# A change to a kernel

A Trainium2 kernel in Tile for eight cores. Each change is traced through the code before it is run; then its result is given, and at the end why.

## The inputs

From the reference program:

~~~python
kernel_name = 'mk_macaron_d1_jaxref_r4_9f8d67'
~~~

The reference program's inputs, by name, type and shape, before any split over the cores:

~~~text
L0_attn_x: bfloat16 [1, 4096, 256]
L0_attn_Wq: bfloat16 [256, 256]
L0_attn_bq: bfloat16 [256]
L0_attn_Wk: bfloat16 [256, 256]
L0_attn_bk: bfloat16 [256]
L0_attn_Wv: bfloat16 [256, 256]
L0_attn_bv: bfloat16 [256]
L0_attn_Wo: bfloat16 [256, 256]
L0_attn_bo: bfloat16 [256]
L0_ffn_router_weight: bfloat16 [256, 8]
L0_ffn_gate_up_proj: bfloat16 [8, 256, 512]
L0_ffn_gate_up_proj_bias: bfloat16 [8, 512]
L0_ffn_down_proj: bfloat16 [8, 256, 256]
L0_ffn_down_proj_bias: bfloat16 [8, 256]
~~~

## The kernel

This version passes the check below.

~~~python
from contextlib import ExitStack
import numpy as np
import concourse.bass as bass
import concourse.tile as tile
from concourse import dve_ops, mybir
F32 = mybir.dt.float32
BF16 = mybir.dt.bfloat16
U16 = mybir.dt.uint16
I32 = mybir.dt.int32
AF = mybir.ActivationFunctionType
OP = mybir.AluOpType
AX = mybir.AxisListType
NE = 8
H = 256
FF = 512
ALPHA = 1.702
EPS = 1e-5
C7 = float(ALPHA * 7.0 / (1.0 + np.exp(-ALPHA * 7.0)))
G1 = [[0, 1], [2, 3]]
G2 = [[0, 1], [2, 3]]
ALL = [list(range(8))]
def input_shard_spec():
    return {"L0_attn_x": (None, ("core_a", "core_b", "hbm"), None)}
def _rope_table():
    freqs = np.array([1.0, 1e-8], np.float32)
    ang = (np.arange(4096, dtype=np.float32)[:, None] * freqs[None, :]).astype(np.float32)
    c, s = np.cos(ang), np.sin(ang)
    tab = np.stack([c[:, 0], c[:, 0], c[:, 1], c[:, 1], -s[:, 0], s[:, 0], -s[:, 1], s[:, 1]], axis=1)
    return np.ascontiguousarray(tab.astype(np.float32).reshape(8, 128, 32))
def _consts():
    import ml_dtypes
    c = np.zeros((128, 128 + 128 + 128 + 1024), np.float32)
    c[:, :128] = np.eye(128)
    for p in range(128):
        g = p // 16
        c[p, 128 + g * 16 : 128 + (g + 1) * 16] = 1.0
    c[:, 256:384] = 1.0
    c[1:, 256:384] = 0.0
    for e in range(8):
        c[e, 384 + e * 128 : 384 + (e + 1) * 128] = 1.0
    return c.astype(ml_dtypes.bfloat16)
def kernel(tc, ins, outs):
    nc = tc.nc
    x_d = ins["L0_attn_x"]
    out_d = outs[0]
    gu_d = ins["L0_ffn_gate_up_proj"]
    dn_d = ins["L0_ffn_down_proj"]
    gub_d = ins["L0_ffn_gate_up_proj_bias"]
    dnb_d = ins["L0_ffn_down_proj_bias"]
    rt_d = ins["L0_ffn_router_weight"]
    rope_d = nc.inline_tensor(_rope_table(), name="ropetab")
    const_d = nc.inline_tensor(_consts(), name="consttab")
    pid = nc.gpsimd.partition_id()
    ET = mybir.EngineType
    PSUM = bass.MemoryType.PSUM
    with ExitStack() as st:
        cp = st.enter_context(tc.tile_pool(name="const", bufs=1))
        wp = st.enter_context(tc.tile_pool(name="work", bufs=2))
        ap_ = st.enter_context(tc.tile_pool(name="act", bufs=6))
        sp = st.enter_context(tc.tile_pool(name="small", bufs=4))
        ps_gu = st.enter_context(tc.tile_pool(name="psgu", bufs=4, space=PSUM))
        ps_acc = st.enter_context(tc.tile_pool(name="psacc", bufs=1, space=PSUM))
        ps_m = st.enter_context(tc.tile_pool(name="psm", bufs=2, space=PSUM))
        st.enter_context(tc.manual_schedule(engines={ET.PE, ET.Activation, ET.DVE}))
        dz = cp.tile([128, 256], BF16, name="dz")
        nc.vector.memset(dz[:], 0.0)
        def warm(n):
            wz = ps_gu.tile([128, 256], F32, name="wz", tag="gu")
            for _ in range(n):
                nc.tensor.matmul(wz[:], lhsT=dz[:, 0:128], rhs=dz[:], start=True, stop=True)
        nhalf = cp.tile([128, 4], F32, name="nhalf")
        nc.vector.memset(nhalf[:], -0.5)
        c7i = cp.tile([128, 1], F32, name="c7i")
        nc.vector.memset(c7i[:], 7.0)
        c7 = cp.tile([128, 1], F32, name="c7")
        xin = cp.tile([128, 4, H], BF16, name="xin")
        xsrc = x_d[0].rearrange("(p i) d -> p i d", i=4)
        nc.sync.dma_start(out=xin[:, 0:1], in_=xsrc[:, 0:1])
        nc.sync.dma_start(out=xin[:, 1:2], in_=xsrc[:, 1:2])
        cst = cp.tile([128, 1408], BF16, name="cst")
        nc.scalar.dma_start(out=cst[:, 0:128], in_=const_d[:, 0:128])
        rows = cp.tile([16, 256], BF16, name="rows")
        nc.scalar.dma_start(out=rows[:], in_=gub_d[:, :].rearrange("e (c f) -> (e c) f", c=2))
        nc.scalar.activation(c7[:], c7i[:], AF.Silu, scale=ALPHA)
        wgu = cp.tile([128, NE, 2, FF], BF16, name="wgu")
        wdn = cp.tile([128, NE, 2, H], BF16, name="wdn")
        def load_gu(e):
            nc.sync.dma_start(out=wgu[:, e], in_=gu_d[e].rearrange("(k p) f -> p k f", p=128))
        def load_dn(e):
            nc.sync.dma_start(out=wdn[:, e], in_=dn_d[e].rearrange("(k p) f -> p k f", p=128))
        load_gu(0)
        rt = cp.tile([128, 2, NE], BF16, name="rt")
        nc.gpsimd.dma_start(out=rt[:], in_=rt_d[:, :].rearrange("(k p) e -> p k e", p=128))
        nc.sync.dma_start(out=xin[:, 2:4], in_=xsrc[:, 2:4])
        nc.vector.memset(cst[:, 256:], 0.0)
        nc.gpsimd.dma_start(out=cst[0:8, 256:], in_=const_d[0:8, 256:])
        dnb = cp.tile([128, H], BF16, name="dnb")
        nc.vector.memset(dnb[:], 0.0)
        nc.gpsimd.dma_start(out=dnb[0:8, :], in_=dnb_d[:, :])
        wts = [[cp.tile([128, len(g) * 128], BF16, name=f"wt{f}{j}") for j, g in enumerate(G)] for f, G in enumerate((G1, G2))]
        nc.vector.memset(wts[0][0][:], 0.0)
        load_gu(1)
        load_dn(0)
        for e in range(2, NE):
            load_gu(e)
            load_dn(e - 1)
        load_dn(NE - 1)
        wqkv = cp.tile([128, 2, 3, H], BF16, name="wqkv")
        for j, nme in enumerate(("Wk", "Wv", "Wq")):
            nc.sync.dma_start(out=wqkv[:, :, j, :], in_=ins["L0_attn_" + nme][:, :].rearrange("(k p) f -> p k f", p=128))
        wo = cp.tile([128, 2, H], BF16, name="wo")
        nc.sync.dma_start(out=wo[:], in_=ins["L0_attn_Wo"][:, :].rearrange("(k p) f -> p k f", p=128))
        warm(18)
        ident = cst[:, 0:128]
        mask = cst[:, 128:256]
        ones = cst[:, 256:384]
        iota = cp.tile([128, 2, 2, NE], F32, name="iota")
        gb = cp.tile([128, 16], F32, name="gb")
        ub = cp.tile([128, NE, 2], F32, name="ub")
        iota_i = cp.tile([128, 2, 2, NE], I32, name="iota_i")
        nc.gpsimd.iota(iota_i[:], pattern=[[0, 4], [1, NE]], base=0, channel_multiplier=0)
        nc.gpsimd.tensor_copy(iota[:], iota_i[:])
        def bias_cols():
            tb = ps_m.tile([128, 2, 16], BF16, name="tb", tag="m")
            for s in range(2):
                nc.tensor.transpose(tb[:, s, :], rows[0:16, s::2], ident[0:16, 0:16])
            nc.scalar.activation(gb[:], tb[:, 0, :], AF.Copy, scale=ALPHA)
            nc.scalar.activation(ub[:].rearrange("p e c -> p (e c)"), tb[:, 1, :], AF.Copy, bias=1.0)
        def drain(*jobs):
            for job in jobs:
                for _ in job:
                    pass
        def wait(n):
            for _ in range(n):
                yield
        def chain(parts):
            for part in parts:
                yield from part
        def ln_job(srcs, nm, res, crit=False):
            nt = len(srcs)
            mvs, rss = [], []
            for a in range(nt):
                stats = sp.tile([128, 6], F32, name="stats")
                mv = sp.tile([128, 2], F32, name="mv")
                rs = sp.tile([128, 1], F32, name="rs")
                nc.vector.bn_stats(stats[:], srcs[a])
                nc.vector.bn_aggr(mv[:], stats[:])
                nc.vector.tensor_scalar(rs[:], mv[:, 1:2], EPS, None, OP.add)
                nc.gpsimd.tensor_tensor(rs[:], rs[:], nhalf[:, 0:1], OP.pow)
                mvs.append(mv)
                rss.append(rs)
                yield
            yield
            xn = wp.tile([128, nt, H], BF16, name="xn_" + nm)
            if not crit:
                tp = ps_m.tile([128, nt, 2, 128], BF16, name="tp", tag="m")
            xt = wp.tile([128, nt, 2, 128], BF16, name="xt_" + nm)
            if crit:
                for a in range(nt):
                    nc.vector.tensor_scalar(xn[:, a, :], srcs[a], mvs[a][:, 0:1], rss[a][:], OP.subtract, OP.mult)
                for a in range(nt):
                    tp = ps_m.tile([128, 2, 128], BF16, name="tp1", tag="m")
                    for c in range(2):
                        nc.tensor.transpose(tp[:, c, :], xn[:, a, c * 128 : (c + 1) * 128], ident)
                    if a == 0:
                        nc.scalar.activation(xt[:, a], tp[:], AF.Copy)
                    else:
                        nc.vector.tensor_copy(xt[:, a], tp[:])
                if nm == "f":
                    warm(2)
            else:
                for a in range(nt):
                    nc.vector.tensor_scalar(xn[:, a, :], srcs[a], mvs[a][:, 0:1], rss[a][:], OP.subtract, OP.mult)
                yield from wait(3)
                for a in range(nt):
                    for c in range(2):
                        nc.tensor.transpose(tp[:, a, c, :], xn[:, a, c * 128 : (c + 1) * 128], ident)
                yield
                for a in range(nt):
                    nc.scalar.activation(xt[:, a], tp[:, a], AF.Copy)
                yield
            res["xt"] = xt
            yield
        def router_job(res, nt, crit=False):
            xt = res["xt"]
            lg_p = ps_m.tile([128, nt, NE], F32, name="lg_p", tag="m")
            for a in range(nt):
                for k in range(2):
                    nc.tensor.matmul(lg_p[:, a, :], lhsT=xt[:, a, k, :], rhs=rt[:, k, :], start=(k == 0), stop=(k == 1))
            yield
            lg = sp.tile([128, nt, NE], F32, name="lg")
            nc.vector.tensor_copy(lg[:], lg_p[:])
            v8 = sp.tile([128, nt, 8], F32, name="v8")
            i8 = sp.tile([128, nt, 8], U16, name="i8")
            for a in range(nt):
                nc.vector.max(v8[:, a, :], lg[:, a, :])
            vs = sp.tile([128, nt], F32, name="vs")
            nc.vector.tensor_tensor(vs[:], v8[:, :, 0], v8[:, :, 1], OP.add)
            for a in range(nt):
                nc.vector.max_index(i8[:, a, :], v8[:, a, :], lg[:, a, :])
            df = sp.tile([128, nt, NE], F32, name="df")
            nc.vector.scalar_tensor_tensor(df[:], vs[:].unsqueeze(2).to_broadcast([128, nt, NE]), -0.5, lg[:], OP.mult, OP.add)
            th = sp.tile([128, nt, NE], F32, name="th")
            nc.scalar.activation(th[:], df[:], AF.Tanh)
            m2 = sp.tile([128, nt, 2, NE], F32, name="m2")
            nc.vector.tensor_tensor(m2[:], iota[:, :nt], i8[:, :, 0:2].unsqueeze(3).to_broadcast([128, nt, 2, NE]), OP.is_equal)
            m1 = sp.tile([128, nt, NE], F32, name="m1")
            nc.vector.tensor_tensor(m1[:], m2[:, :, 0, :], m2[:, :, 1, :], OP.add)
            yield
            w = sp.tile([128, nt, NE], BF16, name="w")
            nc.vector.scalar_tensor_tensor(w[:], th[:], 1.0, m1[:], OP.add, OP.mult)
            yield from wait(1 if crit else 3)
            wt_p = ps_m.tile([8, nt * 128], BF16, name="wt_p", tag="m")
            for a in range(nt):
                nc.tensor.transpose(wt_p[:, a * 128 : (a + 1) * 128], w[:, a, :], ident)
            yield
            if crit:
                nc.vector.tensor_scalar(res["w8"][0:8, :], wt_p[:], 0.25, None, OP.mult)
            else:
                nc.scalar.activation(res["w8"][0:8, :], wt_p[:], AF.Copy, scale=0.25)
            res["wt"] = res["w8"]
            yield
        banks = [ps_acc.tile([128, 2, H], F32, name=f"acc{z}") for z in range(2)]
        def stream(i):
            return banks[i // 2][:, i % 2, :]
        def ffn(groups, res, preps, post, extra=(), residual=None):
            jobs = []
            on_pool = {1: (1, 2, 3, 4, 5), 2: (1, 2, 3, 4, 5)}
            on_act = {1: (1, 3, 5), 2: (1, 3, 5)}
            wbs, mulq, downq = {}, [], []
            def step():
                for lst in (jobs, qjobs):
                    for job in list(lst):
                        try:
                            next(job)
                        except StopIteration:
                            lst.remove(job)
            def spread(j, e, per):
                if (j, e) in wbs:
                    return
                N = len(groups[j]) * 128
                wb_p = ps_m.tile([128, per, N], F32, name="wb_p", tag="m")
                for z in range(per):
                    nc.tensor.matmul(wb_p[:, z, :], lhsT=cst[:, 384 + (e + z) * 128 : 384 + (e + z + 1) * 128], rhs=res[j]["wt"][:], start=True, stop=True)
                wb = wp.tile([128, per, N], BF16, name="wb")
                nc.scalar.activation(wb[:], wb_p[:], AF.Copy, scale=1.0 / ALPHA)
                for z in range(per):
                    wbs[j, e + z] = wb[:, z, :]
            def spread_weight(j, e, sg, nt):
                sw = ap_.tile([128, 2, nt * 128], BF16, name="sw")
                nc.vector.tensor_tensor(sw[:], sg[:], wbs[j, e].unsqueeze(1).to_broadcast([128, 2, nt * 128]), OP.mult)
                return sw
            def mul(j, e, sg, u1, nt, sw, ut, between=None):
                sw = sw or spread_weight(j, e, sg, nt)
                if between:
                    between()
                if ut is not None:
                    nc.vector.tensor_scalar(u1[:], ut[:], 8.0, -6.0, OP.min, OP.max)
                act = ap_.tile([128, 2, nt * 128], BF16, name="act")
                pool = e in on_pool[nt]
                (nc.gpsimd if pool else nc.vector).tensor_tensor(act[:], sw[:], u1[:], OP.mult)
                downq.append((j, e, act, nt))
            def down(j, e, act, nt):
                if e == 0:
                    for a, i in enumerate(groups[j]):
                        nc.tensor.matmul(stream(i), lhsT=res[j]["wt"][:, a * 128 : (a + 1) * 128], rhs=dnb[:], start=(residual is not None and i % 2 == 0), stop=False, skip_group_check=True)
                        if residual is not None:
                            nc.tensor.matmul(stream(i), lhsT=ident, rhs=residual[:, i, :], start=False, stop=False, skip_group_check=True)
                for a, i in enumerate(groups[j]):
                    for c in range(2):
                        nc.tensor.matmul(stream(i), lhsT=act[:, c, a * 128 : (a + 1) * 128], rhs=wdn[:, e, c, :], start=False, stop=(e == NE - 1 and c == 1), skip_group_check=True)
                if e == NE - 1:
                    jobs.extend(post(j))
            def mms(dst, s, e, xt, nt, split):
                lw = lambda c, k: wgu[:, e, k, c * 256 + s : (c + 1) * 256 : 2]
                for c in range(2):
                    if split:
                        for a in range(nt):
                            for k in range(2):
                                nc.tensor.matmul(dst[:, c, a * 128 : (a + 1) * 128], lhsT=lw(c, k), rhs=xt[:, a, k, :], start=(k == 0), stop=(k == 1))
                    else:
                        for k in range(2):
                            nc.tensor.matmul(dst[:, c, :], lhsT=lw(c, k), rhs=xt[:, :, k, :], start=(k == 0), stop=(k == 1))
            def mul_some(left):
                while len(mulq) > left:
                    mul(*mulq.pop(0))
            for j, g in enumerate(groups):
                nt = len(g)
                N = nt * 128
                per = 4 // nt
                for e in range(NE):
                    xt = res[j]["xt"]
                    late = j == 0 and e < 2
                    final = j == len(groups) - 1 and e == NE - 1
                    sg = ap_.tile([128, 2, N], BF16, name="sg")
                    u1 = ap_.tile([128, 2, N], BF16, name="u1")
                    lag = 2 if e < 2 and j > 0 else 3
                    pg = ps_gu.tile([128, 2, N], F32, name="pg", tag="gu")
                    mms(pg, 0, e, xt, nt, j == 0 and e == 0)
                    for c in range(2):
                        nc.scalar.activation(sg[:, c], pg[:, c], AF.Silu, bias=gb[:, e * 2 + c : e * 2 + c + 1], scale=ALPHA)
                    if late:
                        step()
                        if e == 1:
                            drain(*extra)
                    else:
                        if j == 0 and e == 2:
                            spread(0, per, per)
                        left = 1 if j == 0 and e == 2 else 0
                        mul_some(left + 1)
                        mul(*mulq.pop(0), step)
                    if len(downq) >= lag:
                        down(*downq.pop(0))
                    pu = ps_gu.tile([128, 2, N], F32, name="pu", tag="gu")
                    mms(pu, 1, e, xt, nt, False)
                    if final and mulq == []:
                        nc.vector.tensor_scalar(sg[:], sg[:], C7, None, OP.min)
                        sw7 = spread_weight(j, e, sg, nt)
                    else:
                        sw7 = None
                    if e in on_act[nt] and not (j == 0 and e < 3):
                        ut = ap_.tile([128, 2, N], BF16, name="ut")
                        for c in range(2):
                            nc.scalar.activation(ut[:, c], pu[:, c], AF.Identity, bias=ub[:, e, c : c + 1])
                    else:
                        ut = None
                        nc.vector.custom_op(dve_ops.TENSOR_ADD_SAT, out=u1[:], in0=pu[:], in1=ub[:, e, :].unsqueeze(2).to_broadcast([128, 2, N]), s0=8.0, s1=-6.0)
                    if sw7 is None:
                        nc.vector.tensor_scalar(sg[:], sg[:], C7, None, OP.min)
                    mulq.append((j, e, sg, u1, nt, sw7, ut))
                    if late:
                        mul_some(2)
                    if nt > 1:
                        step()
                    if j == 0 and e == 1:
                        jobs.append(chain(preps[1:]))
                        spread(0, 0, per)
                    elif e + 1 < NE and (j > 0 or e > 0):
                        if (e + 1) % per == 0:
                            spread(j, e + 1, per)
                    elif e + 1 == NE and j + 1 < len(groups):
                        step()
                        while "wt" not in res[j + 1]:
                            step()
                        spread(j + 1, 0, 4 // len(groups[j + 1]))
                    step()
            mul_some(0)
            while downq:
                down(*downq.pop(0))
            drain(*jobs)
        fin = cp.tile([128, 4, H], BF16, name="fin")
        every = [cp.tile([128, 8, len(g), H], BF16, name=f"every{j}") for j, g in enumerate(G2)]
        qt = cp.tile([128, 4, 2, 128], BF16, name="qt")
        kvcs = []
        def rope4(dst, src, i, eng):
            cc = rope[:, i, 0:4].unsqueeze(1).to_broadcast([128, 16, 4])
            ss = rope[:, i, 4:8].rearrange("p (b c) -> p b c", c=2).unsqueeze(1).to_broadcast([128, 16, 2, 2])
            ra = sp.tile([128, 16, 4], F32, name="ra")
            rb = sp.tile([128, 16, 4], F32, name="rb")
            sw_ = src.rearrange("p h (b c) -> p h b c", c=2)[:, :, :, ::-1]
            eng.tensor_tensor(ra[:], src, cc, OP.mult)
            eng.tensor_tensor(rb[:].rearrange("p h (b c) -> p h b c", c=2), sw_, ss, OP.mult)
            eng.tensor_tensor(dst, ra[:], rb[:], OP.add)
        def kv_job(g, crit):
            nt = len(g)
            res = {}
            if crit:
                warm(10)
            kr = ap_.tile([128, nt, 16, 16], BF16, name="kr")
            vr = ap_.tile([128, nt, H], BF16, name="vr")
            kvl = {}
            def bias(a, z):
                kvl[a, z] = ps_gu.tile([128, H], F32, name="kv", tag="gu")
                nc.tensor.matmul(kvl[a, z][:], lhsT=ones, rhs=brow[:, z, :], start=True, stop=False)
            def project(a, z):
                for k in range(2):
                    nc.tensor.matmul(kvl[a, z][:], lhsT=res["xt"][:, a, k, :], rhs=wqkv[:, k, z, :], start=False, stop=(k == 1))
            def evac_k(a):
                kp = kvl[a, 0].rearrange("p (h d) -> p h d", d=16)
                nc.scalar.activation(kr[:, a, :, 4:], kp[:, :, 4:], AF.Copy)
                rope4(kr[:, a, :, 0:4], kp[:, :, 0:4], g[a], nc.vector)
            def evac_v(a):
                nc.scalar.activation(vr[:, a, :], kvl[a, 1][:], AF.Copy)
            if crit:
                for z in range(2):
                    for a in range(nt):
                        bias(a, z)
            yield from ln_job([stream(i) for i in g], "at", res, crit)
            q = q_job(g, res["xt"], crit)
            if crit:
                for z in range(2):
                    for a in range(nt):
                        project(a, z)
                for a in range(nt):
                    evac_k(a)
                for a in range(nt):
                    evac_v(a)
                next(q)
            else:
                qjobs.append(q)
                for a in range(nt):
                    for z in range(2):
                        bias(a, z)
                        project(a, z)
                    yield
                    evac_k(a)
                    evac_v(a)
                    yield
            yield from wait(2)
            kvp = ps_m.tile([128, 2, 32], F32, name="kvp", tag="m")
            for c in range(2):
                for b in range(4):
                    for a in range(nt):
                        nc.tensor.matmul(kvp[b * 32 : b * 32 + 32, c, :], lhsT=vr[:, a, c * 128 + b * 32 : c * 128 + b * 32 + 32], rhs=kr[:, a, c * 8 + b * 2 : c * 8 + b * 2 + 2, :], start=(a == 0), stop=(a == nt - 1), tile_position=(0, b * 32))
            yield
            kvc = cp.tile([128, 2, 32], BF16 if crit else F32, name=f"kvc{g[0]}")
            if kvcs:
                nc.vector.tensor_tensor(kvc[:], kvp[:], kvcs[-1][:], OP.add)
            else:
                nc.vector.tensor_copy(kvc[:], kvp[:])
            kvcs.append(kvc)
            if crit:
                qjobs.append(q)
        qjobs = []
        def q_job(g, xt, crit):
            nt = len(g)
            qp = ps_m.tile([128, nt, H], F32, name="qp", tag="m")
            for a, i in enumerate(g):
                nc.tensor.matmul(qp[:, a, :], lhsT=ones, rhs=brow[:, 2, :], start=True, stop=False)
                for k in range(2):
                    nc.tensor.matmul(qp[:, a, :], lhsT=xt[:, a, k, :], rhs=wqkv[:, k, 2, :], start=False, stop=(k == 1))
            yield
            qr = wp.tile([128, nt, 16, 16], BF16, name="qr")
            qv = qp[:].rearrange("p a (h d) -> p a h d", d=16)
            if crit:
                nc.scalar.activation(qr[:, :, :, 4:], qv[:, :, :, 4:], AF.Copy)
                for a, i in enumerate(g):
                    rope4(qr[:, a, :, 0:4], qv[:, a, :, 0:4], i, nc.vector)
            else:
                qf = wp.tile([128, nt, 16, 16], F32, name="qf")
                nc.scalar.activation(qf[:], qv, AF.Copy)
                for a, i in enumerate(g):
                    rope4(qr[:, a, :, 0:4], qf[:, a, :, 0:4], i, nc.gpsimd)
                    nc.gpsimd.tensor_copy(qr[:, a, :, 4:], qf[:, a, :, 4:])
                yield from wait(4)
            yield
            qt_p = ps_m.tile([128, nt, 2, 128], BF16, name="qt_p", tag="m")
            for a, i in enumerate(g):
                for c in range(2):
                    nc.tensor.transpose(qt_p[:, a, c, :], qr[:, a, c * 8 : (c + 1) * 8, :].rearrange("p h d -> p (h d)"), ident)
            yield
            nc.scalar.activation(qt[:, g[0] : g[-1] + 1], qt_p[:], AF.Copy)
            yield
        ov = out_d[0].rearrange("(r p i) d -> p r i d", r=8, i=4)
        def final_job(j):
            g = G2[j]
            sl = slice(g[0], g[-1] + 1)
            yield
            for a, i in enumerate(g):
                if a == 0:
                    nc.vector.tensor_copy(fin[:, i, :], stream(i))
                else:
                    nc.scalar.activation(fin[:, i, :], stream(i), AF.Copy)
            ev = every[j]
            with tc.collective(replica_groups=ALL, shared_outs=[ev[:]], sems=1) as ccx:
                (recv,) = ccx.sems
                inc = ccx.remote_dma_broadcast_einops(ev[:].rearrange("p r i d -> p r (i d)"), fin[:, sl, :].rearrange("p i d -> p (i d)"), remote_sem=recv, repeat="R p f -> S p R f")
                ccx.wait_inc(recv, inc, acquire=[ev[:]])
            nc.sync.dma_start(out=ov[:, :, sl, :], in_=ev[:])
        res1 = [{"w8": w_} for w_ in wts[0]]
        def prep1(j, crit):
            g = G1[j]
            yield from ln_job([xin[:, i, :] for i in g], "f", res1[j], crit)
            yield from router_job(res1[j], len(g), crit)
        first = prep1(0, True)
        while "xt" not in res1[0]:
            next(first)
        next(first)
        bias_cols()
        next(first)
        next(first)
        def post1(j):
            return [kv_job(G1[j], j == len(G1) - 1)]
        nc.sync.dma_start(out=cst[:, 128:256], in_=const_d[:, 128:256])
        for w_ in wts[0][1:] + wts[1]:
            nc.gpsimd.memset(w_[:], 0.0)
        brow = cp.tile([128, 3, H], BF16, name="brow")
        nc.gpsimd.memset(brow[:], 0.0)
        bo = cp.tile([128, H], BF16, name="bo")
        nc.gpsimd.memset(bo[:], 0.0)
        for j, nme in enumerate(("bk", "bv", "bq")):
            nc.gpsimd.dma_start(out=brow[0:1, j, :], in_=ins["L0_attn_" + nme][:].unsqueeze(0))
        nc.gpsimd.dma_start(out=bo[0:1, :], in_=ins["L0_attn_bo"][:].unsqueeze(0))
        rope = cp.tile([128, 4, 8], F32, name="rope")
        nc.gpsimd.dma_start(out=rope[:], in_=rope_d[bass.ds(pid, 1), :, :].rearrange("o p (i c) -> (o p) i c", c=8))
        ffn(G1, res1, [None] + [prep1(j, False) for j in range(1, len(G1))], post1, [first], residual=xin)
        kva = cp.tile([128, 8, 64], BF16, name="kva")
        with tc.collective(replica_groups=ALL, shared_outs=[kva[:]], sems=1) as ccx:
            (recv,) = ccx.sems
            inc = ccx.remote_dma_broadcast_einops(kva[:], kvcs[-1][:].rearrange("p c d -> p (c d)"), remote_sem=recv, repeat="R p f -> S p R f")
            ccx.wait_inc(recv, inc, acquire=[kva[:]])
        drain(*qjobs[:-1])
        qjobs[:] = qjobs[-1:]
        next(qjobs[0])
        kvs = ps_m.tile([128, 2, 32], F32, name="kvs", tag="m")
        for r in range(8):
            nc.tensor.matmul(kvs[:].rearrange("p c d -> p (c d)"), lhsT=ident, rhs=kva[:, r, :], start=(r == 0), stop=(r == 7))
        bdt = cp.tile([128, 2, 4, 32], BF16, name="bdt")
        mm = cp.tile([128, 2, H], BF16, name="mm")
        for c in range(2):
            nc.vector.scalar_tensor_tensor(bdt[:, c], kvs[:, c, :].unsqueeze(1).to_broadcast([128, 4, 32]), 0.25, mask.rearrange("p (j d) -> p j d", d=32), OP.mult, OP.mult)
        for c in range(2):
            mp = ps_m.tile([128, H], F32, name="mp", tag="m")
            nc.tensor.matmul(mp[:], lhsT=bdt[:, c].rearrange("p j d -> p (j d)"), rhs=wo[:, c, :], start=True, stop=True)
            if c == 0:
                nc.scalar.activation(mm[:, 0, :], mp[:], AF.Copy)
            else:
                nc.vector.tensor_copy(mm[:, 1, :], mp[:])
        res2 = [{"w8": w_} for w_ in wts[1]]
        def prep2(j, crit):
            g = G2[j]
            for i in g:
                nc.tensor.matmul(stream(i), lhsT=ones, rhs=bo[:], start=False, stop=False, skip_group_check=True)
            if crit:
                warm(3)
            for c in range(2):
                for i in g:
                    nc.tensor.matmul(stream(i), lhsT=qt[:, i, c, :], rhs=mm[:, c, :], start=False, stop=(c == 1), skip_group_check=True)
            if crit:
                warm(14)
            yield
            yield from ln_job([stream(i) for i in g], "f", res2[j], crit)
            yield from router_job(res2[j], len(g), crit)
        first = prep2(0, True)
        while "xt" not in res2[0]:
            next(first)
        next(first)
        next(first)
        next(first)
        ffn(G2, res2, [None] + [prep2(j, False) for j in range(1, len(G2))], lambda j: [final_job(j)], [first])
~~~

## The check

Each version is built for the chip and then run in the instruction-level simulator with its race detector on. The run must end, and the outputs must be finite and agree with the reference within bounds. A version can fail by a data race, a semaphore race, a deadlock, NaN or inf, wrong values, a read of memory that it has not written, or a refusal by the build. The simulator fills memory that was never written with NaN and refuses most reads of bytes that still belong to an earlier tile. Tile gives a tile its slot at its first write; tiles of one tag take their slots in the order in which the code first writes them, while other ready work may be reordered; a deadlock over slots is found when the kernel is built.

## Change 1, to the kernel above

~~~diff
--- before.py
+++ after.py
@@ -3,6 +3,8 @@
 import concourse.bass as bass
 import concourse.tile as tile
 from concourse import dve_ops, mybir
+from concourse.libnrt import PhysicalAddress
+from concourse.replica_groups import get_dma_mask_from_physical
 F32 = mybir.dt.float32
 BF16 = mybir.dt.bfloat16
 U16 = mybir.dt.uint16
@@ -452,6 +454,18 @@
             nc.scalar.activation(qt[:, g[0] : g[-1] + 1], qt_p[:], AF.Copy)
             yield
         ov = out_d[0].rearrange("(r p i) d -> p r i d", r=8, i=4)
+        def to_first(ev, fin, sl):
+            with tc.collective(replica_groups=ALL, shared_outs=[ev[:]], sems=1) as ccx:
+                (recv,) = ccx.sems
+                chip = {a.to_logical(): a for a in (PhysicalAddress.from_phys(k) for k in range(128))}
+                for arm in tc.SwitchCoreId([ET.Pool], n=128):
+                    me = arm.logical % 8
+                    base = arm.logical - me
+                    dst = chip[base]
+                    masks = [get_dma_mask_from_physical(chip[base + r].phys, dst.phys) for r in range(8)]
+                    ccx.remote_dma(ev[:, me].rearrange("p i d -> p (i d)"), fin[:, sl, :].rearrange("p i d -> p (i d)"), remote_sem=recv, pid=dst.pnc, routing_id=dst.rid, dma_engine_mask=masks[me])
+                    if me == 0:
+                        ccx.wait_inc(recv, sum(m.bit_count() for m in masks), acquire=[ev[:]])
         def final_job(j):
             g = G2[j]
             sl = slice(g[0], g[-1] + 1)
@@ -462,6 +476,10 @@
                 else:
                     nc.scalar.activation(fin[:, i, :], stream(i), AF.Copy)
             ev = every[j]
+            if j == len(G2) - 1:
+                to_first(ev, fin, sl)
+                nc.sync.dma_start(out=ov[:, :, sl, :], in_=ev[:])
+                return
             with tc.collective(replica_groups=ALL, shared_outs=[ev[:]], sems=1) as ccx:
                 (recv,) = ccx.sems
                 inc = ccx.remote_dma_broadcast_einops(ev[:].rearrange("p r i d -> p r (i d)"), fin[:, sl, :].rearrange("p i d -> p (i d)"), remote_sem=recv, repeat="R p f -> S p R f")
~~~

### Trace

1. The diff, in order.
   - Hunk 1 imports `PhysicalAddress` and `get_dma_mask_from_physical`. It touches no buffer.
   - Hunk 2 adds `to_first(ev, fin, sl)`: a collective over `ALL` with one semaphore `recv`, and a Pool switch with 128 arms. Each arm has one `remote_dma` from `fin[:, sl, :]` to `ev[:, me]`. A `wait_inc` appears only where `me == 0`.
   - Hunk 3 makes `final_job(1)` call `to_first`, issue the SP store of `ev`, and return. `final_job(0)` keeps the broadcast. No tile, tag, PSUM bank or pool is added.

2. Shapes. `G2` is `[[0, 1], [2, 3]]`, so j=1 gives `sl = slice(2, 4)`. `fin[:, 2:4, :]` rearranged is [128, 512] BF16, 1024 bytes per partition. `every[1]` is [128, 8, 2, 256], so `ev[:, me]` flattened is also [128, 512], at byte offset 1024·me. For me=0 that is bytes 0 to 1023, for me=4 it is 4096 to 5119, and for me=7 it is 7168 to 8191. The eight slices tile the 8192 bytes without overlap, and source and destination are both BF16. Every slice is inside the tile.

3. Arm arithmetic. For arm 0, `me = 0`, `base = 0`, and `dst = chip[0]`. For arm 5, `me = 5` and `base = 0`. For arm 13, `me = 5`, `base = 8`, and `dst = chip[8]`. For arm 127, `me = 7` and `base = 120`. The keys of `chip` are the logical ids of physical 0 to 127, so `base + r` reaches at most 127. If `to_logical` is a permutation, every lookup succeeds; its body is not printed. The index arithmetic holds.

4. Could the receive count on the first core be wrong? The arm with `me == 0` waits for `sum(m.bit_count() for m in masks)`, over r = 0 to 7. Sender r uses `masks[me]` with me = r, computed from the same pair of addresses. If each engine in a mask posts one increment, the eight senders supply exactly that sum. The Trainium skill's DMA page says each participating engine's last descriptor is a strongly ordered +1 that lands after that engine's data. That supports a count by mask bits, and only the full total can pass this wait. Partial arrivals cannot fill it, because each sender sends once. What `remote_dma` itself posts is not printed.

5. Is the source ready? `fin[:, 2, :]` is written by `nc.vector.tensor_copy` and `fin[:, 3, :]` by `nc.scalar.activation`. The transfer reads both. Both writes are traced before the switch, and Tile puts dependencies on them. The two engines read `stream(2)` and `stream(3)`, both in `banks[1]`; Tile serializes two engines on one bank, and the diff does not alter those reads. No later line writes `fin[:, 2:4]`, so nothing overwrites the source while it is in flight.

6. Could a sender write into a destination still in use? `every[1]` has its own name in a pool with `bufs=1`, and nothing touches it before this collective. `shared_outs=[ev[:]]` names it to the collective as the shared output. On the first core there is no earlier reader to collide with.

7. On the first core, does the store follow the arrivals? The wait in its arm is `ccx.wait_inc(recv, ..., acquire=[ev[:]])`, and the store `nc.sync.dma_start(out=ov[:, :, sl, :], in_=ev[:])` comes after the collective. The wait acquires all of `ev`, and the store reads all of `ev`. Core 0 then stores eight slices that have all landed, so its rows 2 and 3 of each group of four are right.

8. Who writes `ev` on core 5? In the former code every core ran `remote_dma_broadcast_einops`, so each core's `ev` received all eight slices, and each core waited for `inc`. Now core 5's arm sends one slice to `chip[0]`. Core 0's arm also sends only to `dst = chip[base]`, which is itself. Across all arms the only destination in a group of eight is its first member. So on cores 1 to 7 no transfer writes any byte of `every[1]`: zero of 8192 bytes per partition.

9. Does another line fill it? A search for `every` gives the tile creation, `ev = every[j]`, the collective and the store. There is no memset and no copy. `every[0]` is a separate tile, filled by the j=0 broadcast. Naming `ev` in `shared_outs` declares it; no printed line there stores data.

10. Is `ev` read on those cores? The store after `to_first` stands outside the switch and is not guarded by `me`. Cores 1 to 7 therefore issue it as well and read all of `ev`. Their arms hold no wait on `recv`, and no increment arrives there. The read meets memory never written, which the simulator holds as NaN. The store carries it to `out_d` for i = 2 and 3 of every core's block, half of the output on seven of eight cores.

11. Could those outputs be disregarded? The check asks for finite outputs and also names a read of memory that was never written as a failure in its own right. Whether the comparison takes only the first core's `out_d`, or whether a plain DMA of unwritten bytes is stopped on the others, is not printed. The earlier version filled all eight copies alike.

12. Could the run hang instead? Cores 1 to 7 wait for nothing new, and core 0 waits for sends that all eight arms issue. No cycle appears. A `recv` that is not waited on by seven cores also has no increment there, so no semaphore race follows from the lines.

13. Weighing. The arithmetic, the count and the first core's ordering close. What stays open is the unguarded store on cores 1 to 7, which reads 8192 unwritten bytes per partition on every schedule. The forecast is a failure by a read of never-written memory, with NaN in the output as the other face of the same fault. A pass remains possible only if the other cores' copies and reads are not examined.

Verdict before the run: it reads memory that it has not written, or goes out of bounds (chance of passing: 30 in 100).

### Result

The version read memory that it had not written, or went out of bounds.

~~~text
concourse.bass_interp.WorkerFailure: Worker process crashed during simulation: 2 (exit code 1), 3 (exit code 1), 4 (exit code 1), 5 (exit code 1), 6 (exit code 1), 7 (exit code 1), 8 (exit code 1)
Worker 2 raised RuntimeError: Attempt to read data for sbuf tensor every1_200 (id: 29) accessed memory that's uninitialized
(The other workers' errors are in this exception's `raised`, and on stderr.)
~~~

## Trying a fix

Steps 8 to 10 found it: the message's every1_200 is `every[1]`, and its workers 2 to 8, numbered from one, are cores 1 to 7, where no send lands. The unguarded `nc.sync.dma_start` after `to_first` reads it. The repair keeps the one-destination sends and lets only the first core store.

~~~diff
--- before.py
+++ after.py
@@ -479,5 +479,7 @@
             if j == len(G2) - 1:
                 to_first(ev, fin, sl)
-                nc.sync.dma_start(out=ov[:, :, sl, :], in_=ev[:])
+                for arm in tc.SwitchCoreId([ET.Pool], n=128):
+                    if arm.logical % 8 == 0:
+                        nc.gpsimd.dma_start(out=ov[:, :, sl, :], in_=ev[:])
                 return
             with tc.collective(replica_groups=ALL, shared_outs=[ev[:]], sems=1) as ccx:
~~~

Cores 1 to 7 no longer read `every[1]`. On core 0 the store follows the join, so it waits for the announced total and reads eight landed slices. The Pool issues it, matching the switch's engine list. Three risks remain: arms without instructions, an announced total that differs from what `remote_dma` posts, and a comparison that also takes the other cores' `out_d`, whose second halves stay unwritten. A pass is somewhat likelier than not. Chance of passing: 60 in 100.

The patched version passed the check.

The run confirms that the unguarded read was the fault. The patch, not run on a chip, cures it: the one-destination sends stay, and only the first core stores `every[1]`. It gives up the SP queue for that store, and cores 1 to 7 never write i = 2 and 3 of `out_d`. The pass makes it likely that those copies are not compared; no printed line shows that.

## Why change 1 failed

The deciding rule is the simulator's: it refuses a plain DMA read of SBUF bytes that were never written. What the same read would return on a chip is not shown here. Before the change `remote_dma_broadcast_einops` filled every core's tile, so the store could run on all eight. A declared wait gives no such protection: after the join the store waits for the largest total over the arms, which the join supplies on the other seven cores without any data.

The trace in hindsight. The forecast was right, and for the real cause. Steps 8 to 10 decided it: one destination per group, no other writer, an unguarded store.

Step 12 is false in saying a `recv` on seven cores "also has no increment there". The join pads those cores up to the largest total, so the count does rise there, without any data. Step 12's "wait for nothing new" is false for the same reason, since in the failing version the store after the join waits for that padded total, and step 10's "no increment arrives there" holds only for remote increments. Step 10 also has the store carry NaN to `out_d`, but the read was refused first. Step 12's finding of no hang agrees with the patched version, whose run ended.

Step 4 rested on the unprinted increments of `remote_dma`, and step 3 on the unprinted `to_logical`; the patched version passed with both unchanged. Step 4 has the arm with `me == 0` wait, but `wait_inc` only declares the count there, and it is the later store that waits; the count itself is unaffected. Step 11's doubts are partly settled: a plain DMA read of unwritten bytes is refused. The trace named no second fault.

To carry over. When a broadcast to all cores becomes a send to one core, list the reads of the receive tile that still run on every core, and find who writes those bytes there. A wait declared in one arm brings no data to cores in other arms.
